# Whole macaron block in raw Bass: two routed low-rank FFN passes around a selective scan, five engines synchronised by hand with semaphores

A Trainium2 kernel in raw Bass, reviewed for correctness before it was run.

## The reference

~~~python
import numpy as np
import jax
import jax.numpy as jnp
def _softmax(x, axis=-1):
    return jax.nn.softmax(x, axis=axis)
def _gelu(x):
    return jax.nn.gelu(x, approximate=True)
def _silu(x):
    return jax.nn.silu(x)
def _sigmoid(x):
    return jax.nn.sigmoid(x)
def _layernorm(x, axis=-1, eps=1e-05):
    m = jnp.mean(x, axis=axis, keepdims=True)
    v = jnp.var(x, axis=axis, keepdims=True)
    return (x - m) / jnp.sqrt(v + eps)
def _scatter_add(tgt, idx, src, axis=0):
    return tgt.at[idx].add(src)
def _segment_sum(src, seg, n):
    return jax.ops.segment_sum(src, seg, n)
kernel_name = 'mk_macaron_d1_jaxref_r2_d80416'
def setup_inputs(seed: int=0):
    np.random.seed(seed)
    _w = jnp.asarray
    def _L0_attn_setup():
        import jax, jax.numpy as jnp
        import numpy as np
        BSZ, T, D, N, R = (2, 1024, 1024, 16, 128)
        key = jax.random.key(seed)
        ks = jax.random.split(key, 5)
        x = jax.random.normal(ks[0], (BSZ, T, D), dtype=jnp.float32)
        W_xproj = jax.random.normal(ks[1], (R + 2 * N, D), dtype=jnp.float32) * 0.02
        W_dt = jax.random.normal(ks[2], (D, R), dtype=jnp.float32) * 0.02
        b_dt = jnp.exp(jax.random.uniform(ks[3], (D,), minval=np.log(0.001), maxval=np.log(0.1)).astype(jnp.float32))
        A_log = jax.random.normal(ks[4], (D, N), dtype=jnp.float32) * 0.01
        D_param = jnp.ones((D,), dtype=jnp.float32)
        return {'x': x, 'W_xproj': W_xproj, 'W_dt': W_dt, 'b_dt': b_dt, 'A_log': A_log, 'D_param': D_param}
    _L0_attn_in = _L0_attn_setup()
    def _L0_ffn_setup():
        import jax, jax.numpy as jnp
        import numpy as np
        TOPK = 4
        key = jax.random.key(seed)
        k_x, k_a, k_b, k_w, k_bias = jax.random.split(key, 5)
        b, s, h, j, a, r = (4, 1024, 1024, 1024, 64, 16)
        x = jax.random.normal(k_x, (b, s, h), dtype=jnp.float32)
        A = jax.random.normal(k_a, (a, r, h), dtype=jnp.float32) * 0.02
        B = jax.random.normal(k_b, (a, j, r), dtype=jnp.float32) * 0.02
        W = jax.random.normal(k_w, (j, h), dtype=jnp.float32) * 0.02
        bias = jax.random.normal(k_bias, (j,), dtype=jnp.float32) * 0.02
        return {'x': x, 'A': A, 'B': B, 'W': W, 'bias': bias}
    _L0_ffn_in = _L0_ffn_setup()
    _d = {'L0_attn_x': _L0_attn_in['x'], 'L0_attn_W_xproj': _L0_attn_in['W_xproj'], 'L0_attn_W_dt': _L0_attn_in['W_dt'], 'L0_attn_b_dt': _L0_attn_in['b_dt'], 'L0_attn_A_log': _L0_attn_in['A_log'], 'L0_attn_D_param': _L0_attn_in['D_param'], 'L0_ffn_A': _L0_ffn_in['A'], 'L0_ffn_B': _L0_ffn_in['B'], 'L0_ffn_W': _L0_ffn_in['W'], 'L0_ffn_bias': _L0_ffn_in['bias']}
    _x0 = _d['L0_attn_x']
    _d['L0_attn_x'] = jax.random.normal(jax.random.fold_in(jax.random.key(seed), 1), (2, 2048, 1024), dtype=_x0.dtype)
    del _x0
    return _d
def reference(L0_attn_x, L0_attn_W_xproj, L0_attn_W_dt, L0_attn_b_dt, L0_attn_A_log, L0_attn_D_param, L0_ffn_A, L0_ffn_B, L0_ffn_W, L0_ffn_bias):
    def _L0_attn_ref(x, W_xproj, W_dt, b_dt, A_log, D_param):
        import jax, jax.numpy as jnp
        import numpy as np
        BSZ, T, D, N, R = (2, 1024, 1024, 16, 128)
        r = W_dt.shape[1]
        n = A_log.shape[1]
        xz = jnp.einsum('btd,rd->btr', x, W_xproj)
        delta_r = xz[..., :r]
        B_mat = xz[..., r:r + n]
        C_mat = xz[..., r + n:]
        delta = jax.nn.softplus(jnp.einsum('btr,dr->btd', delta_r, W_dt) + b_dt)
        A = -jnp.exp(A_log)
        dA = jnp.exp(delta[..., None] * A)
        Bu = delta[..., None] * B_mat[:, :, None, :] * x[..., None]
        def step(h, inp):
            dA_t, Bu_t, C_t = inp
            h = dA_t * h + Bu_t
            y = jnp.sum(h * C_t[:, None, :], axis=-1)
            return (h, y)
        h0 = jnp.zeros((x.shape[0], x.shape[2], n), dtype=Bu.dtype)
        _, ys = jax.lax.scan(step, h0, (dA.swapaxes(0, 1), Bu.swapaxes(0, 1), C_mat.swapaxes(0, 1)))
        y = ys.swapaxes(0, 1)
        return y + x * D_param
    def _L0_ffn_ref(x, A, B, W, bias):
        import jax, jax.numpy as jnp
        import numpy as np
        TOPK = 4
        vecs = jnp.einsum('arh,bsh->bsar', A, x)
        arrows = jnp.linalg.norm(vecs, axis=-1)
        _, idx = jax.lax.top_k(arrows, TOPK)
        routes = jax.nn.one_hot(idx, arrows.shape[-1], dtype=x.dtype).sum(-2) / TOPK
        v = jnp.einsum('bsa,bsar->bsr', routes, vecs)
        delta = jnp.einsum('bsa,ajr,bsr->bsj', routes, B, v)
        base = jnp.einsum('bsh,jh->bsj', x, W) + bias
        return base + delta
    x = L0_attn_x
    x = x + 0.5 * _L0_ffn_ref(_layernorm(x, axis=-1), L0_ffn_A, L0_ffn_B, L0_ffn_W, L0_ffn_bias)
    x = x + _L0_attn_ref(_layernorm(x, axis=-1), L0_attn_W_xproj, L0_attn_W_dt, L0_attn_b_dt, L0_attn_A_log, L0_attn_D_param)
    x = x + 0.5 * _L0_ffn_ref(_layernorm(x, axis=-1), L0_ffn_A, L0_ffn_B, L0_ffn_W, L0_ffn_bias)
    return x
_drawn_inputs = setup_inputs
def setup_inputs(seed=0):
    import zlib
    import numpy as np
    out = dict(_drawn_inputs(seed))
    spreads = {'L0_attn_D_param': (1.0, 0.2)}
    factors = {'L0_attn_b_dt': 5.578, 'L0_attn_A_log': 8.0, 'L0_ffn_A': 3.11, 'L0_ffn_bias': 3.66}
    for name, (base, spread) in spreads.items():
        noise = np.random.default_rng([zlib.crc32(name.encode()), seed]).standard_normal(out[name].shape)
        drawn = base * np.exp(spread * noise) if base else spread * noise
        out[name] = jnp.asarray(drawn.astype(out[name].dtype))
    for name, factor in factors.items():
        out[name] = (out[name] * factor).astype(out[name].dtype)
    return out
~~~

## The kernel

A first version; none has passed the check yet.

The kernel computes FFN, selective scan and FFN for two batches in four phases, overlapping the scan of one batch with the FFN units of the other. FFN matmuls run as three fp16 products of high and low parts with power-of-two scales, so that the top-4 routing matches fp32. The scan works on 256-token chunks. ScalarE writes the decays to PSUM, VectorE scans and reduces, and GpSimd forms B·dx and part of the C product. Layer norm uses a Ln/Exp seed with one Newton step, and DRAM scratch tensors carry x2, the transposed norm and y between phases.

~~~python
import concourse.bass as bass
from concourse import mybir
from contextlib import ExitStack
P = 128
TC = 256
NH = 8
TOPK = 4
EPS = 1e-5
X_SCALE = 1024.0
V_SCALE = 2.0 ** -21
POOL_C = 5
def build(nc, x, AT, BT, WT, bias, WxT, WdtT, b_dt, A_log, D_par, out):
    f32, f16, bf16, i32 = mybir.dt.float32, mybir.dt.float16, mybir.dt.bfloat16, mybir.dt.int32
    ALU, ACT, AX = mybir.AluOpType, mybir.ActivationFunctionType, mybir.AxisListType
    RMAX = bass.bass_isa.ReduceOp.max
    BSZ, T, D = x.shape
    KD = D // P
    R16 = 16
    NE = AT.shape[1] // R16
    NS = A_log.shape[2]
    RX = WdtT.shape[0]
    NX = WxT.shape[1]
    NTOK = BSZ * T
    UB = T // P
    GB = UB // 2
    NF1 = BSZ * UB
    HF = D // 2
    KB = KD // 2
    NT = 2 * KD
    SLOT_TILES = [len(range(n, KD, 3)) for n in range(3)]
    x_r = x.rearrange("b t d -> (b t) d")
    out_r = out.rearrange("b t d -> (b t) d")
    x2_d = nc.dram_tensor("x2_scratch", (NTOK, D), f32, kind="Internal").ap()
    xnT_d = nc.dram_tensor("xnT_scratch", (D, NTOK), f32, kind="Internal").ap()
    yT_d = nc.dram_tensor("yT_scratch", (D, NTOK), f32, kind="Internal").ap()
    dr_d = nc.dram_tensor("delta_rank_scratch", (RX, NTOK), f32, kind="Internal").ap()
    bc_d = nc.dram_tensor("bc_scratch", (2 * NS, NTOK), f32, kind="Internal").ap()
    xnT_k = xnT_d.rearrange("(k p) t -> p k t", p=P)
    yT_k = yT_d.rearrange("(k p) t -> p k t", p=P)
    ctx = ExitStack()
    with ctx:
        def sb(name, shape, dt=f32):
            return ctx.enter_context(nc.sbuf_tensor(name, shape, dt))
        def sem(name):
            return ctx.enter_context(nc.semaphore(name))
        wA = sb("wA", [P, 2, KD, D], f16)
        wB = sb("wB", [P, 2, KD, D], f16)
        wW = sb("wW", [P, 2, KD, D], f16)
        wx = sb("wx", [P, KD, NX])
        wdt = sb("wdt", [RX, D])
        mreg = sb("mreg", [P, 2 * NS * TC + 3 * (NH + 1) * TC + 9 * TC])
        o = 0
        Bb = mreg[:, o:o + NS * TC].rearrange("p (n t) -> p n t", n=NS); o += NS * TC
        Cb = mreg[:, o:o + NS * TC].rearrange("p (n t) -> p n t", n=NS); o += NS * TC
        Tr = mreg[:, o:o + 3 * (NH + 1) * TC].rearrange("p (s n t) -> p s n t", s=3, n=NH + 1); o += 3 * (NH + 1) * TC
        xt = mreg[:, o:o + 3 * TC].rearrange("p (s t) -> p s t", s=3); o += 3 * TC
        dl = mreg[:, o:o + 2 * TC].rearrange("p (s t) -> p s t", s=2); o += 2 * TC
        dx = mreg[:, o:o + 2 * TC].rearrange("p (s t) -> p s t", s=2); o += 2 * TC
        lab = mreg[:, o:o + TC]; o += TC
        drT = mreg[:, o:o + TC]; o += TC
        stage = [mreg[:, n * KD * D:(n + 1) * KD * D].rearrange("p (k n) -> p k n", k=KD) for n in range(2)]
        xin = sb("xin", [P, 2, D])
        xn = sb("xn", [P, D])
        aux = sb("aux", [P, KD, P])
        auxf = aux[:, :, :].rearrange("p k t -> p (k t)")
        xT = sb("xT", [P, 2, KD, P], f16)
        sel = sb("sel", [P, D])
        sel3 = sel[:, :].rearrange("p (a r) -> p a r", r=R16)
        un = sel[:, :].bitcast(f16).rearrange("p (c a r) -> p c a r", c=2, r=R16)
        un2 = sel[:, :].bitcast(f16).rearrange("p (c k q) -> p c k q", c=2, k=KD)
        uT = sb("uT", [P, 2, KD, P], f16)
        drs = sb("drs", [P, P])
        bcs = sb("bcs", [P, P])
        brow = sb("brow", [P, D], bf16)
        onesb = sb("onesb", [P, P], bf16)
        idf = sb("idf", [P, P])
        idh = sb("idh", [P, P], f16)
        nA = sb("nA", [P, KD, NS])
        hst = sb("hst", [P, KD, NS])
        bdt = sb("bdt", [P, KD])
        Dp = sb("Dp", [P, KD])
        n2 = sb("n2", [P, NE + 4])
        n2m = sb("n2m", [P, NE + 4])
        top = sb("top", [P, 8])
        mask = sb("mask", [P, NE])
        vs = sb("vs", [P, R16])
        vh = sb("vh", [P, 2, R16], f16)
        amx = sb("amx", [P, 4])
        amr = sb("amr", [P, 4])
        sc = sb("sc", [P, 16])
        lnb = {n: {k: sb(f"{n}_{k}", [P, w]) for k, w in
                   (("st", 12), ("mv", 2), ("ve", 1), ("r0", 1), ("t", 1), ("r", 1), ("nm", 1))} for n in ("ln1", "ln2")}
        def pb(name, shape, dt=f32):
            return ctx.enter_context(nc.psum_tensor(name, shape, dt))
        pv = pb("pv", [P, 2, HF])
        po = pb("po", [P, 2, HF])
        pt = pb("pt", [P, HF])
        pA = pb("pA", [P, 2, 2, TC])
        pz = pb("pz", [P, HF])
        pth = pt[:, :].bitcast(f16)
        s_wld = [sem(f"s_wld{n}") for n in range(3)]
        s_cst = sem("s_cst"); s_idz = sem("s_idz"); s_id = sem("s_id"); s_amx = sem("s_amx"); s_amr = sem("s_amr")
        s_scl = sem("s_scl"); s_whi = sem("s_whi"); s_wlo = sem("s_wlo"); s_bp = sem("s_bp"); s_bmv = sem("s_bmv")
        s_nA = sem("s_nA")
        s_set = sem("s_set")
        s_ldx = [sem(f"s_ldx{n}") for n in range(2)]
        s_ldy = sem("s_ldy")
        s_stx = [sem(f"s_stx{n}") for n in range(2)]
        s_stn = sem("s_stn"); s_stp = sem("s_stp")
        s_mv = sem("s_mv"); s_sd = sem("s_sd"); s_rs = sem("s_rs"); s_xn = sem("s_xn")
        s_xT = sem("s_xT"); s_xhi = sem("s_xhi"); s_xlo = sem("s_xlo")
        s_vec = sem("s_vec"); s_sq = sem("s_sq"); s_gm = sem("s_gm"); s_u = sem("s_u"); s_uT = sem("s_uT"); s_uc = sem("s_uc")
        s_base = sem("s_base")
        s_out = sem("s_out"); s_res = sem("s_res")
        s_mv2 = sem("s_mv2"); s_sd2 = sem("s_sd2"); s_rs2 = sem("s_rs2"); s_xn2 = sem("s_xn2")
        s_nT = sem("s_nT"); s_nc = sem("s_nc"); s_pj = sem("s_pj"); s_pc = sem("s_pc")
        s_yT = sem("s_yT"); s_ya = sem("s_ya")
        s_ldr = sem("s_ldr"); s_ldb = [sem(f"s_ldb{n}") for n in range(2)]; s_ldc = [sem(f"s_ldc{n}") for n in range(2)]
        s_ldt = [sem(f"s_ldt{n}") for n in range(3)]; s_sty = [sem(f"s_sty{n}") for n in range(3)]
        s_z = sem("s_z"); s_ab = sem("s_ab"); s_l = sem("s_l"); s_zm = sem("s_zm"); s_dl = sem("s_dl"); s_dx = sem("s_dx")
        s_dA = sem("s_dA"); s_dAf = [sem(f"s_dAf{n}") for n in range(2)]
        s_bu = sem("s_bu"); s_h = sem("s_h"); s_cm = sem("s_cm"); s_rd = sem("s_rd"); s_y = sem("s_y")
        block = ctx.enter_context(nc.Block())
        def num(g, p):
            return g * 2 + p
        def after(g, p):
            return (g, 1) if p == 0 else (g + 1, 0)
        def phases(eng, pair, opening, between):
            opening(0, 1)
            with eng.Fori(0, GB) as g:
                pair(g, None, 1, False)
            between(1)
            with eng.Fori(GB, 2 * GB - 1) as g:
                pair(g, g - GB, 1, False)
            pair(2 * GB - 1, GB - 1, 1, True)
            between(2)
            opening(2 * GB, 2)
            with eng.Fori(2 * GB, 3 * GB - 1) as g:
                pair(g, g - GB, 2, False)
            pair(3 * GB - 1, 2 * GB - 1, 2, True)
            between(3)
            opening(3 * GB, 2)
            with eng.Fori(3 * GB, 4 * GB - 1) as g:
                pair(g, None, 2, False)
            pair(4 * GB - 1, None, 2, True)
        @block.sync
        def _(sp):
            sp.dma_start(stage[0], AT.rearrange("(k p) n -> p k n", p=P)).then_inc(s_wld[0], 16)
            sp.dma_start(stage[1], WT.rearrange("(k p) n -> p k n", p=P)).then_inc(s_wld[2], 16)
            sp.dma_start(bdt[:, :], b_dt).then_inc(s_cst, 16)
            sp.dma_start(Dp[:, :], D_par).then_inc(s_cst, 16)
            sp.dma_start(nA[:, :, :], A_log).then_inc(s_cst, 16)
            sp.dma_start(wx[:, :, :], WxT.rearrange("(k p) n -> p k n", p=P)).then_inc(s_cst, 16)
            sp.dma_start(wdt[:, :], WdtT).then_inc(s_cst, 16)
            sp.dma_start(uT[0:1, :, :, :].rearrange("p c k t -> p (c k t)").bitcast(f32), bias).then_inc(s_cst, 16)
            sp.wait_ge(s_whi, 1)
            sp.wait_ge(s_wlo, 1)
            sp.dma_start(stage[0], BT.rearrange("(k p) n -> p k n", p=P)).then_inc(s_wld[1], 16)
            sp.wait_ge(s_bp, 1)
            for n in range(2):
                sp.dma_start(brow[n + 1:n + 2, :], auxf[0:1, n * HF:(n + 1) * HF].bitcast(bf16)).then_inc(s_bmv, 16)
            def at(v):
                return v if isinstance(v, int) else sp.snap(v)
            def load_unit(g, p, kind, waits=True):
                u = num(g, p)
                row = at((u if kind == 1 else u - NF1) * P)
                sp.wait_ge(s_stx[p], g * 16)
                if kind == 1:
                    if waits:
                        sp.wait_ge(s_xn2, u - 1)
                    sp.dma_start(xin[:, p, :], x_r[bass.ds(row, P), :]).then_inc(s_ldx[p], 16)
                else:
                    v = u - NF1
                    sp.dma_start(xin[:, p, :], x2_d[bass.ds(row, P), :]).then_inc(s_ldx[p], 16)
                    sp.wait_ge(s_yT, v * 2)
                    sp.dma_start(aux[:, :, :], yT_k[:, :, bass.ds(row, P)]).then_inc(s_ldy, 16)
            def load_tile(q, dt, col):
                sp.wait_ge(s_sty[dt % 3], q * (16 * SLOT_TILES[dt % 3]) + 16 * (dt // 3))
                sp.dma_start(xt[:, dt % 3, :], xnT_k[:, dt, bass.ds(col, TC)]).then_inc(s_ldt[dt % 3], 16)
            def store_tile(q, dt, col):
                sp.wait_ge(s_y, q * KD + dt + 1)
                sp.dma_start(yT_k[:, dt, bass.ds(col, TC)], xt[:, dt % 3, :]).then_inc(s_sty[dt % 3], 16)
            def spread(q, h, what, col):
                dst, row = (Bb, 0) if what == "b" else (Cb, NS)
                s = (s_ldb if what == "b" else s_ldc)[h]
                src = bc_d[row + h * NH:row + (h + 1) * NH, bass.ds(col, TC)].partition_broadcast(P)
                sp.dma_start(dst[:, h * NH:(h + 1) * NH, :], src).then_inc(s, 16)
            def load_chunk(q):
                col = at(q * TC)
                sp.wait_ge(s_z, q * KD)
                sp.dma_start(drT[:, :], dr_d[:, bass.ds(col, TC)]).then_inc(s_ldr, 16)
                for h in range(2):
                    sp.wait_ge(s_bu, q * NT)
                    spread(q, h, "b", col)
                for dt in range(3):
                    load_tile(q, dt, col)
                for h in range(2):
                    sp.wait_ge(s_rd, q * NT)
                    spread(q, h, "c", col)
            def opening(g, kind):
                load_unit(g, 0, kind, waits=False)
            def between(phase):
                if phase == 1:
                    sp.wait_ge(s_stn, 16 * UB)
                    sp.wait_ge(s_stp, 32 * UB)
                if phase == 2:
                    sp.wait_ge(s_stn, 16 * NF1)
                    sp.wait_ge(s_stp, 32 * NF1)
                if phase > 1:
                    for n in range(2):
                        sp.wait_ge(s_stx[n], 16 * (phase * GB))
                    for n in range(3):
                        sp.wait_ge(s_sty[n], 16 * (phase - 1) * GB * SLOT_TILES[n])
                if phase in (1, 2):
                    load_chunk((phase - 1) * GB)
            def pair(g, q, kind, last):
                col = None if q is None else at(q * TC)
                for p in range(2):
                    u = num(g, p)
                    row = at((u if kind == 1 else u - NF1) * P)
                    g2, p2 = after(g, p)
                    if not (last and p == 1):
                        load_unit(g2, p2, kind)
                    for i in range(KD // 2):
                        if i == 2:
                            sp.wait_ge(s_res, u * 2 + 2)
                            dst = (x2_d if kind == 1 else out_r)[bass.ds(row, P), :]
                            sp.dma_start(dst, xin[:, p, :]).then_inc(s_stx[p], 16)
                        if q is not None:
                            dt = p * (KD // 2) + i - 1
                            if dt >= 0:
                                store_tile(q, dt, col)
                                if dt + 3 < KD:
                                    load_tile(q, dt + 3, col)
                    if kind == 1:
                        sp.wait_ge(s_nc, u * 2 + 2)
                        sp.dma_start(xnT_k[:, :, bass.ds(row, P)], aux[:, :, :]).then_inc(s_stn, 16)
                        sp.wait_ge(s_pc, u + 1)
                        sp.dma_start(dr_d[:, bass.ds(row, P)], drs[:, :]).then_inc(s_stp, 16)
                        sp.dma_start(bc_d[:, bass.ds(row, P)], bcs[P - 2 * NS:P, :]).then_inc(s_stp, 16)
                if q is not None:
                    store_tile(q, KD - 1, col)
                if q is not None and not last:
                    load_chunk(q + 1)
            phases(sp, pair, opening, between)
            for n in range(2):
                sp.wait_ge(s_stx[n], 16 * 4 * GB)
        @block.gpsimd
        def _(pool):
            pool.memset(idf[:, :], 0.0).then_inc(s_idz, 1)
            pool.memset(idh[:, :], 0.0).then_inc(s_idz, 1)
            pool.wait_ge(s_idz, 2)
            for m in (idf, idh):
                pool.affine_select(out=m[:, :], in_=m[:, :], compare_op=ALU.not_equal, fill=1.0, base=0,
                                   pattern=[[-1, P]], channel_multiplier=1).then_inc(s_id, 1)
            pool.memset(onesb[:, :], 1.0).then_inc(s_id, 1)
            for n in range(3):
                pool.wait_ge(s_amx, n + 1)
                pool.partition_all_reduce(amr[:, n:n + 1], amx[:, n:n + 1], P, RMAX).then_inc(s_amr, 1)
            def times_b(q, k):
                dt, h = k // 2, k % 2
                if k % 2 == 0:
                    pool.wait_ge(s_dx, q * KD + dt + 1)
                if dt == 0:
                    pool.wait_ge(s_ldb[h], q * 16 + 16)
                pool.wait_ge(s_rd, q * NT + max(k - 2, 0))
                dst = Tr[:, k % 3, 0:NH, :]
                pool.tensor_tensor(dst, Bb[:, h * NH:(h + 1) * NH, :],
                                   dx[:, dt % 2, :].unsqueeze(1).broadcast_to([P, NH, TC]), ALU.mult).then_inc(s_bu, 1)
            def times_c(q, k):
                dt, h = k // 2, k % 2
                pool.wait_ge(s_h, q * NT + k + 1)
                if dt == 0:
                    pool.wait_ge(s_ldc[h], q * 16 + 16)
                dst = Tr[:, k % 3, 0:POOL_C, :]
                pool.tensor_tensor(dst, dst, Cb[:, h * NH:h * NH + POOL_C, :], ALU.mult).then_inc(s_cm, 1)
            def chunk(q):
                times_b(q, 0)
                for k in range(NT):
                    if k + 1 < NT:
                        times_b(q, k + 1)
                    times_c(q, k)
            with pool.Fori(0, BSZ * GB) as q:
                chunk(q)
        @block.tensor
        def _(pe):
            pe.wait_ge(s_id, 3)
            def blocks(dst, src, sem_done, idt):
                for k in range(KB):
                    last = nc.tensor.transpose(dst[:, k * P:(k + 1) * P], src(k), idt)
                last.then_inc(sem_done, 1)
            def norm_blocks(g, p, half):
                u = num(g, p)
                if half == 0:
                    pe.wait_ge(s_xn, u + 1)
                else:
                    pe.wait_ge(s_xhi, u * 2 + 1)
                    pe.wait_ge(s_xlo, u * 2 + 1)
                blocks(pt, lambda k: xn[:, (half * KB + k) * P:(half * KB + k + 1) * P], s_xT, idf[:, :])
            def y_blocks(g, p, half):
                v = num(g, p) - NF1
                if half == 0:
                    pe.wait_ge(s_ldy, v * 16 + 16)
                else:
                    pe.wait_ge(s_ya, v * 2 + 1)
                blocks(pt, lambda k: aux[:, half * KB + k, :], s_yT, idf[:, :])
            def product(dst, lhs, w, nb, first, stop):
                for k in range(KD):
                    for n, (a, b) in enumerate(((0, 0), (0, 1), (1, 0))):
                        last = nc.tensor.matmul(dst, lhs[:, a, k, :], w[:, b, k, nb * HF:(nb + 1) * HF],
                                                start=(first and k == 0 and n == 0), stop=(stop and k == KD - 1 and n == 2))
                return last
            def experts(g, p, nb):
                u = num(g, p)
                if nb == 0:
                    pe.wait_ge(s_xhi, u * 2 + 2)
                    pe.wait_ge(s_xlo, u * 2 + 2)
                    pe.wait_ge(s_gm, u)
                product(pv[:, nb, :], xT, wA, nb, True, True).then_inc(s_vec, 1)
            def base(g, p, nb):
                u = num(g, p)
                pe.wait_ge(s_res, u * 2)
                nc.tensor.matmul(po[:, nb, :], onesb[:, :], brow[:, nb * HF:(nb + 1) * HF], start=True, stop=False)
                product(po[:, nb, :], xT, wW, nb, False, False)
            def routed_blocks(g, p, part):
                u = num(g, p)
                pe.wait_ge(s_u, u * 2 + 1 + part)
                if part == 1:
                    pe.wait_ge(s_uc, u * 2 + 1)
                for k in range(KD):
                    last = nc.tensor.transpose(pth[:, k * P:(k + 1) * P], un2[:, part, k, :], idh[:, :])
                last.then_inc(s_uT, 1)
            def routed(g, p, nb):
                u = num(g, p)
                if nb == 0:
                    pe.wait_ge(s_uc, u * 2 + 2)
                product(po[:, nb, :], uT, wB, nb, False, True).then_inc(s_out, 1)
            def scan_inputs(g, p):
                u = num(g, p)
                pe.wait_ge(s_xn2, u + 1)
                for half in range(2):
                    if half:
                        pe.wait_ge(s_nc, u * 2 + 1)
                    blocks(pt, lambda k: xn[:, (half * KB + k) * P:(half * KB + k + 1) * P], s_nT, idf[:, :])
                pe.wait_ge(s_nc, u * 2 + 2)
                for n, col in enumerate((0, NX - P)):
                    for k in range(KD):
                        last = nc.tensor.matmul(pt[:, n * P:(n + 1) * P], wx[:, k, col:col + P], aux[:, k, :],
                                                start=(k == 0), stop=(k == KD - 1))
                last.then_inc(s_pj, 1)
            def z(q, dt):
                if dt == 0:
                    pe.wait_ge(s_ldr, q * 16 + 16)
                pe.wait_ge(s_ab, q * KD + dt)
                pe.wait_ge(s_zm, q * KD + dt)
                nc.tensor.matmul(pz[:, 0:TC], wdt[:, dt * P:(dt + 1) * P], drT[:, :], start=True, stop=True).then_inc(s_z, 1)
            def lead(g, p):
                norm_blocks(g, p, 0)
                norm_blocks(g, p, 1)
            def opening(g, kind):
                if kind == 2:
                    y_blocks(g, 0, 0)
                    y_blocks(g, 0, 1)
                    pe.wait_ge(s_ya, (num(g, 0) - NF1) * 2 + 2)
                lead(g, 0)
                for nb in range(2):
                    experts(g, 0, nb)
            def between(phase):
                pass
            pe.wait_ge(s_cst, 16 * 6)
            first = [True]
            def pair(g, q, kind, last):
                for p in range(2):
                    u = num(g, p)
                    g2, p2 = after(g, p)
                    more = not (last and p == 1)
                    d0 = p * (KD // 2)
                    if q is not None and p == 0:
                        z(q, 0)
                    base(g, p, 0)
                    if kind == 2 and more:
                        y_blocks(g2, p2, 0)
                    if q is not None:
                        z(q, d0 + 1)
                    base(g, p, 1)
                    if kind == 2 and more:
                        y_blocks(g2, p2, 1)
                        pe.wait_ge(s_ya, (u + 1 - NF1) * 2 + 2)
                    elif kind == 1:
                        pe.wait_ge(s_pc, u)
                    routed_blocks(g, p, 0)
                    routed_blocks(g, p, 1)
                    routed(g, p, 0)
                    if more:
                        norm_blocks(g2, p2, 0)
                    if q is not None:
                        z(q, d0 + 2)
                    routed(g, p, 1)
                    if more:
                        norm_blocks(g2, p2, 1)
                    if q is not None:
                        z(q, d0 + 3)
                    if more:
                        experts(g2, p2, 0)
                        experts(g2, p2, 1)
                    if q is not None and p == 0:
                        z(q, KD // 2)
                    if kind == 1:
                        scan_inputs(g, p)
            pe.wait_ge(s_wlo, 3)
            pe.wait_ge(s_whi, 3)
            pe.wait_ge(s_bmv, 32)
            phases(pe, pair, opening, between)
        @block.scalar
        def _(act):
            for n, (w, st, col) in enumerate(((wA, 0, 0), (wB, 0, 1), (wW, 1, 2))):
                act.wait_ge(s_scl, 1 if n == 0 else 2)
                for k in range(KD):
                    last = nc.scalar.activation(w[:, 0, k, :], stage[st][:, k, :], ACT.Identity, scale=sc[:, col:col + 1])
                last.then_inc(s_whi, 1)
            act.wait_ge(s_cst, 16 * 6)
            nc.scalar.activation(nA[:, :, :], nA[:, :, :], ACT.Exp).then_inc(s_nA, 1)
            def seed(ln, s_in, s_done, u):
                b = lnb[ln]
                act.wait_ge(s_in, u + 1)
                nc.scalar.activation(b["r0"][:, :], b["ve"][:, :], ACT.Ln)
                act.drain()
                nc.scalar.activation(b["r0"][:, :], b["r0"][:, :], ACT.Exp, scale=-0.5).then_inc(s_done, 1)
            def normed(g, p):
                u = num(g, p)
                act.wait_ge(s_rs, u + 1)
                nc.scalar.activation(xn[:, :], xin[:, p, :], ACT.Identity, scale=lnb["ln1"]["r"][:, :],
                                     bias=lnb["ln1"]["nm"][:, :]).then_inc(s_xn, 1)
            def high(g, p, half):
                u = num(g, p)
                act.wait_ge(s_xT, u * 2 + 1 + half)
                nc.scalar.activation(xT[:, 0, half * KB:(half + 1) * KB, :].rearrange("p k t -> p (k t)"), pt[:, :],
                                     ACT.Copy).then_inc(s_xhi, 1)
            def squares(g, p, nb):
                u = num(g, p)
                act.wait_ge(s_vec, u * 2 + 1 + nb)
                if nb == 0:
                    act.wait_ge(s_uT, u * 2)
                nc.scalar.activation(sel[:, nb * HF:(nb + 1) * HF], pv[:, nb, :], ACT.Square).then_inc(s_sq, 1)
            def routed_copy(g, p, part):
                u = num(g, p)
                act.wait_ge(s_uT, u * 2 + 1 + part)
                nc.scalar.activation(uT[:, part, :, :].rearrange("p k t -> p (k t)"), pth[:, :], ACT.Copy).then_inc(s_uc, 1)
            def normed2(g, p):
                u = num(g, p)
                act.wait_ge(s_rs2, u + 1)
                act.wait_ge(s_xn2, u)
                nc.scalar.activation(xn[:, :], xin[:, p, :], ACT.Identity, scale=lnb["ln2"]["r"][:, :],
                                     bias=lnb["ln2"]["nm"][:, :]).then_inc(s_xn2, 1)
            def scan_input_copies(g, p, half):
                u = num(g, p)
                act.wait_ge(s_nT, u * 2 + 1 + half)
                if half == 0:
                    act.wait_ge(s_stn, u * 16)
                nc.scalar.activation(auxf[:, half * HF:(half + 1) * HF], pt[:, :], ACT.Copy).then_inc(s_nc, 1)
            def projection_copies(g, p):
                u = num(g, p)
                act.wait_ge(s_pj, u + 1)
                act.wait_ge(s_stp, u * 32)
                nc.scalar.activation(drs[:, :], pt[:, 0:P], ACT.Copy)
                nc.scalar.activation(bcs[P - 2 * NS:P, :], pt[P - 2 * NS:P, P:2 * P], ACT.Copy)
                act.drain().then_inc(s_pc, 1)
            def softplus(q, dt):
                m = q * KD + dt
                act.wait_ge(s_z, m + 1)
                act.wait_ge(s_dl, m)
                nc.scalar.activation(lab, pz[:, 0:TC], ACT.Abs, bias=bdt[:, dt:dt + 1]).then_inc(s_ab, 1)
                act.drain()
                nc.scalar.activation(lab, lab, ACT.Exp, scale=-1.0)
                act.drain()
                nc.scalar.activation(lab, lab, ACT.Ln, bias=1.0).then_inc(s_l, 1)
            def decays(q, k):
                dt, h = k // 2, k % 2
                if h == 0:
                    act.wait_ge(s_dl, q * KD + dt + 1)
                for j in range(NH // 2):
                    act.wait_ge(s_dAf[j % 2], q * (2 * NT) + 2 * k + j // 2)
                    for i in range(2):
                        n = h * NH + 2 * j + i
                        last = nc.scalar.activation(pA[:, j % 2, i, :], dl[:, dt % 2, :], ACT.Exp, scale=nA[:, dt, n:n + 1])
                    last.then_inc(s_dA, 1)
            def opening(g, kind):
                seed("ln1", s_mv, s_sd, num(g, 0))
                normed(g, 0)
                high(g, 0, 0)
                high(g, 0, 1)
                squares(g, 0, 0)
                squares(g, 0, 1)
            def between(phase):
                if phase == 1:
                    act.wait_ge(s_set, 1)
            def pair(g, q, kind, last):
                for p in range(2):
                    u = num(g, p)
                    g2, p2 = after(g, p)
                    more = not (last and p == 1)
                    def half(h):
                        if q is None:
                            return
                        k = p * KD + h
                        decays(q, k)
                        if h % 2 == 0 and k // 2 + 1 < KD:
                            softplus(q, k // 2 + 1)
                    if q is not None and p == 0:
                        softplus(q, 0)
                    half(0)
                    routed_copy(g, p, 0)
                    routed_copy(g, p, 1)
                    if more:
                        seed("ln1", s_mv, s_sd, u + 1)
                    half(1)
                    if more:
                        normed(g2, p2)
                    half(2)
                    if more:
                        high(g2, p2, 0)
                    half(3)
                    if more:
                        high(g2, p2, 1)
                    half(4)
                    if kind == 1:
                        seed("ln2", s_mv2, s_sd2, u)
                    half(5)
                    if kind == 1:
                        if more:
                            act.wait_ge(s_xT, u * 2 + 4)
                        normed2(g, p)
                    half(6)
                    if more:
                        squares(g2, p2, 0)
                        squares(g2, p2, 1)
                    if kind == 1:
                        scan_input_copies(g, p, 0)
                        scan_input_copies(g, p, 1)
                    half(7)
                    if kind == 1:
                        projection_copies(g, p)
            phases(act, pair, opening, between)
        @block.vector
        def _(dve):
            V = nc.vector
            V.memset(sc[:, :], 0.0)
            V.memset(brow[:, :], 0.0)
            V.memset(n2[:, NE:NE + 4], -1.0)
            order = ((0, 0, 0), (1, 0, 1), (2, 1, 2))
            dve.drain()
            def largest(n, st, ld):
                dve.wait_ge(s_wld[ld], 16)
                V.tensor_reduce(amx[:, n:n + 1], stage[st].rearrange("p k n -> p (k n)"), AX.X, ALU.max,
                                apply_absolute_value=True).then_inc(s_amx, 1)
            def power(n):
                dve.wait_ge(s_amr, n + 1)
                V.tensor_scalar(sc[:, 8:9].bitcast(i32), amr[:, n:n + 1].bitcast(i32), 0x7F800000, None, ALU.bitwise_and)
                dve.drain()
                V.tensor_scalar(sc[:, 8:9], sc[:, 8:9], 2.0 ** -40, 2.0 ** 40, ALU.max, ALU.min)
                dve.drain()
                V.reciprocal(sc[:, 9:10], sc[:, 8:9])
                dve.drain()
                V.tensor_scalar(sc[:, 4 + n:5 + n], sc[:, 9:10], 2.0 ** 13, None, ALU.mult)
                dve.drain()
            def low(w, st, col, n):
                dve.wait_ge(s_whi, n + 1)
                for k in range(KD):
                    last = V.scalar_tensor_tensor(w[:, 1, k, :], stage[st][:, k, :], sc[:, col:col + 1], w[:, 0, k, :],
                                                  ALU.mult, ALU.subtract)
                last.then_inc(s_wlo, 1)
            largest(*order[0])
            power(0)
            V.tensor_copy(sc[:, 0:1], sc[:, 4:5]).then_inc(s_scl, 1)
            low(wA, 0, 0, 0)
            largest(*order[1])
            largest(*order[2])
            power(1)
            power(2)
            V.tensor_tensor(sc[:, 10:11], sc[:, 4:5], sc[:, 5:6], ALU.mult)
            dve.drain()
            V.tensor_scalar(sc[:, 10:11], sc[:, 10:11], 2.0 ** -7, None, ALU.mult)
            V.tensor_scalar(sc[:, 11:12], sc[:, 6:7], X_SCALE, None, ALU.mult)
            dve.drain()
            V.tensor_tensor(sc[:, 12:13], sc[:, 10:11], sc[:, 11:12], ALU.min)
            V.reciprocal(sc[:, 13:14], sc[:, 4:5])
            dve.drain()
            V.tensor_scalar(sc[:, 1:2], sc[:, 12:13], sc[:, 13:14], 2.0 ** 7, ALU.mult, ALU.mult)
            V.reciprocal(sc[:, 14:15], sc[:, 12:13])
            V.tensor_scalar(sc[:, 2:3], sc[:, 12:13], 1.0 / X_SCALE, None, ALU.mult).then_inc(s_scl, 1)
            dve.drain()
            V.tensor_scalar(sc[:, 3:4], sc[:, 14:15], 0.5, None, ALU.mult)
            dve.wait_ge(s_cst, 16 * 6)
            brw = uT[0:1, :, :, :].rearrange("p c k t -> p (c k t)").bitcast(f32)
            b2, b3 = (auxf[0:1, n * HF:(n + 1) * HF].bitcast(bf16) for n in range(2))
            V.tensor_scalar(xn[0:1, :], brw, sc[0:1, 12:13], None, ALU.mult)
            dve.drain()
            V.tensor_copy(brow[0:1, :], xn[0:1, :])
            dve.drain()
            V.tensor_tensor(xn[0:1, :], xn[0:1, :], brow[0:1, :], ALU.subtract)
            dve.drain()
            V.tensor_copy(b2, xn[0:1, :])
            dve.drain()
            V.tensor_tensor(xn[0:1, :], xn[0:1, :], b2, ALU.subtract)
            dve.drain()
            V.tensor_copy(b3, xn[0:1, :]).then_inc(s_bp, 1)
            low(wB, 0, 1, 1)
            low(wW, 1, 2, 2)
            dve.wait_ge(s_nA, 1)
            V.tensor_scalar(nA[:, :, :], nA[:, :, :], -1.0, None, ALU.mult).then_inc(s_set, 1)
            def stats(ln, src, s_done):
                b = lnb[ln]
                for n in range(2):
                    V.bn_stats(b["st"][:, 6 * n:6 * n + 6], src[:, n * HF:(n + 1) * HF])
                dve.drain()
                V.bn_aggr(b["mv"][:, :], b["st"][:, :])
                dve.drain()
                V.tensor_scalar(b["ve"][:, :], b["mv"][:, 1:2], EPS, None, ALU.add).then_inc(s_done, 1)
            def refine(ln, scale, s_in, s_done, u):
                b = lnb[ln]
                dve.wait_ge(s_in, u + 1)
                V.scalar_tensor_tensor(b["t"][:, :], b["r0"][:, :], b["ve"][:, :], b["r0"][:, :], ALU.mult, ALU.mult)
                dve.drain()
                V.tensor_scalar(b["t"][:, :], b["t"][:, :], -0.5 * scale, 1.5 * scale, ALU.mult, ALU.add)
                dve.drain()
                V.tensor_tensor(b["r"][:, :], b["r0"][:, :], b["t"][:, :], ALU.mult)
                dve.drain()
                V.scalar_tensor_tensor(b["nm"][:, :], b["mv"][:, 0:1], -1.0, b["r"][:, :], ALU.mult, ALU.mult).then_inc(s_done, 1)
            def unit_stats(g, p, kind):
                dve.wait_ge(s_ldx[p], g * 16 + 16)
                if kind == 2:
                    v = num(g, p) - NF1
                    for half in range(2):
                        dve.wait_ge(s_yT, v * 2 + 1 + half)
                        dst = xin[:, p, half * HF:(half + 1) * HF]
                        V.tensor_tensor(dst, pt[:, :], dst, ALU.add).then_inc(s_ya, 1)
                    dve.drain()
                stats("ln1", xin[:, p, :], s_mv)
            def unit_refine(u):
                refine("ln1", X_SCALE, s_sd, s_rs, u)
            def low_part(g, p, half):
                u = num(g, p)
                dve.wait_ge(s_xhi, u * 2 + 1 + half)
                hi = xT[:, 0, half * KB:(half + 1) * KB, :].rearrange("p k t -> p (k t)")
                lo = xT[:, 1, half * KB:(half + 1) * KB, :].rearrange("p k t -> p (k t)")
                V.tensor_tensor(lo, pt[:, :], hi, ALU.subtract).then_inc(s_xlo, 1)
            def route(g, p):
                u = num(g, p)
                for nb in range(2):
                    dve.wait_ge(s_sq, u * 2 + 1 + nb)
                    V.tensor_reduce(n2[:, nb * NE // 2:(nb + 1) * NE // 2], sel3[:, nb * NE // 2:(nb + 1) * NE // 2, :],
                                    AX.X, ALU.add)
                dve.drain()
                V.max(top[:, :], n2[:, 0:NE])
                dve.drain()
                V.memset(top[:, TOPK:8], -1.0)
                dve.drain()
                V.match_replace(out=n2m[:, :], in_to_replace=top[:, :], in_values=n2[:, :], imm_value=-1.0)
                dve.drain()
                V.tensor_scalar(mask[:, :], n2m[:, 0:NE], 0.0, None, ALU.is_lt)
                dve.drain()
                V.tensor_tensor(sel3, pv[:, :, :].rearrange("p b (a r) -> p (b a) r", r=R16),
                                mask[:, :].unsqueeze(2).broadcast_to([P, NE, R16]), ALU.mult).then_inc(s_gm, 1)
                dve.drain()
                V.tensor_reduce(vs[:, :], sel[:, :].rearrange("p (a r) -> p r a", r=R16), AX.X, ALU.add)
                dve.drain()
                V.tensor_scalar(vh[:, 0, :], vs[:, :], V_SCALE, None, ALU.mult)
                dve.drain()
                V.scalar_tensor_tensor(vh[:, 1, :], vs[:, :], V_SCALE, vh[:, 0, :], ALU.mult, ALU.subtract)
                for part in range(2):
                    if part:
                        dve.drain()
                    V.tensor_tensor(un[:, part, :, :], mask[:, :].unsqueeze(2).broadcast_to([P, NE, R16]),
                                    vh[:, part, :].unsqueeze(1).broadcast_to([P, NE, R16]), ALU.mult).then_inc(s_u, 1)
            def result(g, p, nb):
                u = num(g, p)
                dve.wait_ge(s_out, u * 2 + 1 + nb)
                dst = xin[:, p, nb * HF:(nb + 1) * HF]
                V.scalar_tensor_tensor(dst, po[:, nb, :], sc[:, 3:4], dst, ALU.mult, ALU.add).then_inc(s_res, 1)
            def delta(q, dt):
                m = q * KD + dt
                s = dt % 2
                dve.wait_ge(s_z, m + 1)
                if dt >= 2:
                    dve.wait_ge(s_dA, q * (4 * NT) + 8 * (dt - 1))
                else:
                    dve.wait_ge(s_dA, q * (4 * NT))
                dve.wait_ge(s_ab, m + 1)
                V.tensor_scalar(dl[:, s, :], pz[:, 0:TC], bdt[:, dt:dt + 1], 0.0, ALU.add, ALU.max).then_inc(s_zm, 1)
                dve.drain()
                dve.wait_ge(s_l, m + 1)
                V.tensor_tensor(dl[:, s, :], dl[:, s, :], lab, ALU.add).then_inc(s_dl, 1)
                dve.drain()
                dve.wait_ge(s_ldt[dt % 3], q * (16 * SLOT_TILES[dt % 3]) + 16 * (dt // 3 + 1))
                dve.wait_ge(s_bu, q * NT + max(2 * dt - 2, 0))
                V.tensor_tensor(dx[:, s, :], dl[:, s, :], xt[:, dt % 3, :], ALU.mult).then_inc(s_dx, 1)
            def scan(q, k):
                dt, h = k // 2, k % 2
                slot = k % 3
                dve.wait_ge(s_bu, q * NT + k + 1)
                for j in range(NH // 2):
                    dve.wait_ge(s_dA, q * (4 * NT) + 4 * k + j + 1)
                    for i in range(2):
                        n = 2 * j + i
                        last = V.tensor_tensor_scan(Tr[:, slot, n, :], pA[:, j % 2, i, :], Tr[:, slot, n, :],
                                                    hst[:, dt, h * NH + n:h * NH + n + 1], ALU.mult, ALU.add)
                    last.then_inc(s_dAf[j % 2], 1)
                dve.drain()
                V.tensor_copy(hst[:, dt, h * NH:(h + 1) * NH], Tr[:, slot, 0:NH, TC - 1]).then_inc(s_h, 1)
                if POOL_C < NH:
                    dve.drain()
                    if dt == 0:
                        dve.wait_ge(s_ldc[h], q * 16 + 16)
                    rest = Tr[:, slot, POOL_C:NH, :]
                    V.tensor_tensor(rest, rest, Cb[:, h * NH + POOL_C:(h + 1) * NH, :], ALU.mult)
            def reduce(q, k):
                dt, h = k // 2, k % 2
                s = dt % 3
                dve.drain()
                dve.wait_ge(s_cm, q * NT + k + 1)
                if h == 0:
                    V.tensor_reduce(Tr[:, (k + 1) % 3, NH, :], Tr[:, k % 3, 0:NH, :].rearrange("p n t -> p t n"),
                                    AX.X, ALU.add).then_inc(s_rd, 1)
                else:
                    V.tensor_reduce(Tr[:, (k + 1) % 3, NH, :], Tr[:, k % 3, :, :].rearrange("p n t -> p t n"),
                                    AX.X, ALU.add)
                    dve.drain()
                    V.scalar_tensor_tensor(xt[:, s, :], xt[:, s, :], Dp[:, dt:dt + 1], Tr[:, (k + 1) % 3, NH, :],
                                           ALU.mult, ALU.add).then_inc(s_y, 1)
                    V.drain().then_inc(s_rd, 1)
            def opening(g, kind):
                unit_stats(g, 0, kind)
                unit_refine(num(g, 0))
                low_part(g, 0, 0)
                low_part(g, 0, 1)
            def between(phase):
                if phase in (1, 2):
                    dve.drain()
                    V.memset(hst[:, :, :], 0.0)
                    dve.drain()
            def pair(g, q, kind, last):
                for p in range(2):
                    u = num(g, p)
                    g2, p2 = after(g, p)
                    more = not (last and p == 1)
                    def half(h):
                        if q is None:
                            return
                        k = p * KD + h
                        scan(q, k)
                        if h % 2 == 0 and k // 2 + 1 < KD:
                            delta(q, k // 2 + 1)
                        if k > 0:
                            reduce(q, k - 1)
                    if q is not None and p == 0:
                        delta(q, 0)
                    route(g, p)
                    if more:
                        unit_stats(g2, p2, kind)
                    half(0)
                    if more:
                        unit_refine(u + 1)
                    half(1)
                    half(2)
                    if more:
                        low_part(g2, p2, 0)
                    result(g, p, 0)
                    half(3)
                    if more:
                        low_part(g2, p2, 1)
                    result(g, p, 1)
                    if kind == 1:
                        dve.drain()
                        stats("ln2", xin[:, p, :], s_mv2)
                    half(4)
                    if kind == 1:
                        refine("ln2", 1.0, s_sd2, s_rs2, u)
                    for h in range(5, 8):
                        half(h)
                if q is not None:
                    reduce(q, NT - 1)
            phases(dve, pair, opening, between)
def kernel(L0_attn_x, L0_attn_W_xproj, L0_attn_W_dt, L0_attn_b_dt, L0_attn_A_log, L0_attn_D_param,
           L0_ffn_A, L0_ffn_B, L0_ffn_W, L0_ffn_bias):
    import numpy as np
    import concourse.bacc as bacc
    from concourse.bass_utils import run_bass_kernel_spmd
    c = np.ascontiguousarray
    x = np.asarray(L0_attn_x)
    D = x.shape[2]
    A, B, W = np.asarray(L0_ffn_A), np.asarray(L0_ffn_B), np.asarray(L0_ffn_W)
    blocks = D // P
    arrays = {
        "x": c(x),
        "AT": c(A.reshape(-1, D).T),
        "BT": c(B.transpose(0, 2, 1).reshape(-1, B.shape[1])),
        "WT": c(W.T),
        "bias": c(np.asarray(L0_ffn_bias).reshape(1, -1)),
        "WxT": c(np.asarray(L0_attn_W_xproj).T),
        "WdtT": c(np.asarray(L0_attn_W_dt).T),
        "b_dt": c(np.asarray(L0_attn_b_dt).reshape(blocks, P).T),
        "A_log": c(np.asarray(L0_attn_A_log).reshape(blocks, P, -1).transpose(1, 0, 2)),
        "D_par": c(np.asarray(L0_attn_D_param).reshape(blocks, P).T),
    }
    nc = bacc.Bacc("TRN2", target_bir_lowering=False, num_devices=1)
    args = [nc.dram_tensor(n, a.shape, mybir.dt.from_np(a.dtype), kind="ExternalInput").ap() for n, a in arrays.items()]
    out = nc.dram_tensor("out", x.shape, mybir.dt.float32, kind="ExternalOutput").ap()
    build(nc, *args, out)
    r = run_bass_kernel_spmd(nc, [arrays], core_ids=[0])
    return r.results[0]["out"]
~~~

## The check

The check is the build for the chip, then a run in the instruction-level simulator with its race detector on. The run must end, and the outputs must be finite and agree with the reference within bounds. The ways it can end:

A. it passes
B. a data race: two accesses to the same memory (SBUF, PSUM or DRAM) that nothing orders, a PSUM bank conflict among them
C. a semaphore race: a wait that different increments can meet, or an increment or clear that is not ordered with a wait and can change what the wait sees
D. deadlock or hang: instructions wait on each other for ever, whether the build finds the cycle, the simulator stops, or the run times out
E. NaN or inf turns up in an output or on the way
F. wrong values: finite, but they differ from the reference by more than the check allows
G. a read of memory that was never written or still holds another tile's data, or an access out of bounds
H. the build refuses the kernel: no space, an operand or instruction that the hardware rules do not allow, or a check of the builder such as low-precision accumulation
I. the chip stops the program with an error

## The review, before the run

Sizes: KD=8, GB=8, NF1=32, NT=16, SLOT_TILES=[3,3,2].

**Space.** PSUM is pv 2 + po 2 + pt 1 + pA 2 + pz 1 = 8 banks, exactly full. SBUF sums to 212,216 bytes per partition, or about 212,640 if each tensor is padded to 32 bytes. The Trainium skill's SBUF page leaves about 208 KiB (212,992) after the descriptor scratch. It fits, but coarser padding would not.

**mreg aliasing.** stage[0] covers Bb and Cb exactly; stage[1] covers Tr, xt and dl. The first chunk load follows `sp.wait_ge(s_stn, 16 * UB)`, which depends on PE work gated by `pe.wait_ge(s_wlo, 3)`. Safe.

**pt, the busiest bank.**
- `low_part` waits s_xhi, so ScalarE and VectorE never read it together.
- The second norm half waits s_xhi and s_xlo.
- Routed transposes wait s_pc (kind 1) or s_ya (kind 2).
- The next norm blocks follow s_uc ≥ 2u+2.
- At the kind 2 opening, s_ldy follows s_stp, hence s_pc.

**Other banks.**
- pv is reused after s_gm.
- po is reused after s_res ≥ 2u; each nb has its own bank, so one group's `start` cannot clear the other's bits.
- pz: `delta` waits s_ab, and `z` waits s_ab and s_zm.
- pA: each half receives two s_dAf increments per k, matching `q * (2 * NT) + 2 * k + j // 2`. s_dA counts 4 per k, 64 per chunk.

**Tr ring of three.** `times_b(k)` waits s_rd ≥ 16q+max(k-2,0), so reduce(k-3) is done. reduce(k) puts its partial in row NH of slot (k+1)%3, and the odd half includes that row. Pool multiplies rows 0–4 and VectorE rows 5–7, all after the scan. dx is protected by s_bu ≥ 2dt-2, dl by s_dA ≥ 8(dt-1), and lab by s_dl.

**xin, xn, sel.** Reloading xin waits s_stx and `s_xn2, u - 1`. normed2 waits s_xT ≥ 2u+4 before replacing xn. Squares wait s_uT ≥ 2u before overwriting un, which aliases sel.

**DMA semaphores.** Each xt slot has at most one load or store in flight, because load waits s_sty and store waits s_y. s_stp takes two DMAs per unit, and ScalarE waits `u * 32` before the next pair can be issued. s_cst and s_bmv are waited only at their totals. Phase changes wait for all stores to x2, yT, xnT, dr and bc that the next phase reads.

**Deadlock trace, unit with a chunk.** delta(3) in half 4 needs load_tile(3), which SP issues after s_y ≥ 8q+1 from reduce(1) in half 2. delta(4) needs load_tile(4), after s_res (following half 3) and reduce(3) in half 4. delta(5) needs reduce(5) in half 6. In p=1, tiles 6 and 7 load before the s_res wait. z(q,2) needs normed, which needs unit_refine, placed before half 1. In kind 2, y_blocks need route and unit_stats, and route needs nothing later from PE. No cycle found.

**Same-engine hazards.** The VectorE page warns that program order alone does not protect a dependent read. Chains in refine, route, delta, scan, reduce and the scale setup have drains or a semaphore round trip. sc1 reaches ScalarE through the later increment on sc2, relying on in-order completion.

**Numerics.** u carries 2^-11·sA and B carries sc12/sA·2^7, giving sc12/16; sc3 = 0.5/sc12 undoes it. With sA=2^15, sB=2^17 and sW=2^17, sc12=2^25 and fp16 weights stay below 2^14. The bias uses three bf16 rows, with the other brow rows zeroed. In match_replace the four -1 entries of top match n2's -1 tail. A near-tie in top-4 could flip a rare token by a small amount.

**Layout.** bcs rows 96–127 are projection columns 128–159, B then C. The `(a r)` order agrees across AT, un2 and BT.

Least trust: the SBUF margin of a few hundred bytes, then the Tr hand-offs among Pool, ScalarE and VectorE.

A 0.62, B 0.10, C 0.03, D 0.06, E 0.02, F 0.07, G 0.02, H 0.07, I 0.01

Forecast: A

## The result

The version passed the check.

## Why

No earlier try and no run with a part left out is shown. The pass settles that the whole kernel builds and that its run in the simulator ends, raises no race and agrees with the reference within the check's bounds. The reasons below come from reading the code, and every slip named is not run.

**Tr ring, three slots, GpSimd and VectorE.** `pool.wait_ge(s_rd, q * NT + max(k - 2, 0))` makes `times_b(k)` wait for reduce(k-3), the last reader of slot k%3. With k-3 in its place, `times_b(3)` could overwrite slot 0 while reduce(0) reads it: GpSimd's earlier wait on `s_h` proves only that scan(k-2) has ended, and reduce(k-3) comes after that scan. With k in its place there would be a cycle. In VectorE's code scan(k) stands before reduce(k-1). GpSimd would wait in `times_b(k)` for reduce(k-1), while scan(k) waits for that `times_b` through `s_bu`.

**pt in kind 1 units.** `pe.wait_ge(s_pc, u)` keeps the routed transposes of unit u off the bank until ScalarE has copied out the projections of unit u-1. In phase 1 nothing else orders these two. `s_u` reaches back to the squares of unit u, which ScalarE issues before the projection copies of unit u-1.

**Decays in pA.** `j % 2` selects a bank, so ScalarE writes one while VectorE scans the other. Each k gives two increments to each `s_dAf`, and the wait `q * (2 * NT) + 2 * k + j // 2` asks for exactly the earlier uses of that bank. One less would let ScalarE write a bank under the scan.

**dl, dx and lab.** `s_dA` at 8(dt-1) means that all decays of tile dt-2 have been formed. `s_bu` at 2dt-2 means that its two products are done. `s_dl` at m frees `lab` for the next Abs.

**DMA counts.** `s_stp` takes 32 per unit. ScalarE's `act.wait_ge(s_stp, u * 32)` precedes `s_pc`, which precedes the next two stores, so increments of different units never mix. The `s_sty` and `s_ldt` waits use 3, 3 and 2 tiles per chunk. A flat 3 would ask slot 2 for stores that never come, and the run would hang.

**SP order.** In the first unit of a pair, tile 3 is loaded before the wait on `s_res`, and tile 4 after it. VectorE needs tile 3 in half 4 and tile 4 in half 6, both after `result(g, p, 1)`, so the order closes.

**Numbers.** Each FFN product has three fp16 terms; the low-times-low term is dropped, and the low parts are themselves rounded to fp16. The scales are powers of two and cancel: u·B carries sc12/16, where 1/16 is the reference's division by TOPK taken twice, and `sc[:, 3:4]` holds 0.5/sc12. Wrong by one power of two, `V_SCALE` would double or halve the routed term.

**What stays open.** The pass does not tell which waits are needed and which repeat an order that already holds. It does not give the error against the bound, whether any token's routing flipped, or how many SBUF bytes were left.

## On a chip

A simulator pass leaves open timing and precision on silicon: the kernel leans on `dve.drain()` between dependent VectorE operations, and its layer norm and softplus on table-based Ln and Exp. The Trainium skill's VectorE page reports stale reads on trn2 between dependent VectorE operations with no semaphore between them, and counts its automatic pipeline flush as no protection; whether the explicit drains here are enough was not run on a chip. How GpSimd's SBUF reads and VectorE's two-input operations block each other on the shared port would show only in speed.

## The review in hindsight

The forecast was right. What decided it was tracing each reused buffer to the wait that frees it with its offset, as in "`times_b(k)` waits s_rd ≥ 16q+max(k-2,0), so reduce(k-3) is done", and walking the SP queue tile by tile against VectorE's halves. The SBUF sum of 212,216 bytes is right, and the build accepted it.

Two flaws are real. The closing line speaks of "the Tr hand-offs among Pool, ScalarE and VectorE", but ScalarE does not touch Tr in the scan; its decays reach the scan through pA and `s_dA`. And "A near-tie in top-4 could flip a rare token by a small amount" gives a size that was not worked out: a flip swaps one of four routes for that token. How close a tie must be depends on the split products, which drop the low-times-low term and round the low parts to fp16, and, in the second FFN, on the error that the scan brings in; neither was worked out.

A chance of 0.10 for a data race was a fair reserve, since the review pointed at no pair of accesses that lacked an order.

## What to carry to other kernels

In a kernel with hand-written semaphores, write down for each reused buffer its last readers on every engine, and check that the waits before the next write cover each reader's increment, directly or through a later one (for a reader on the writing engine an explicit drain serves too), with the offset worked out for the first trips and across a chunk boundary. Then check the other side: a wait must not ask for something that stands behind its own result in another engine's order. Where DMAs share a semaphore, wait at totals, or show that an earlier wait has drained it before the next is issued; the skill's DMA page says that intermediate counts do not tell which bytes have landed.
